# A change to a kernel

A Trainium2 kernel in raw Bass. Each change is traced through the code before it is run; then its result is given, and at the end why.

## The inputs

From the reference program:

~~~python
kernel_name = 'mk_xattn_seq_d1_seqx_r8_1ea554'
~~~

The reference program's inputs, by name, type and shape:

~~~text
x: float32 [32, 56, 512]
ctx_4096: float32 [32, 1500, 512]
mask_BxS2_bf1: bool [32, 1500]
L0_xattn_Wq: float32 [512, 512]
L0_xattn_Wout: float32 [512, 512]
L0_xattn_ln_gamma: float32 [512]
L0_xattn_ln_beta: float32 [512]
~~~

## The kernel

This version passes the check below. Parts that the changes do not touch are left out, as marked.

~~~python
import concourse.bass as bass
from concourse import mybir
from contextlib import ExitStack
F32 = mybir.dt.float32
BF16 = mybir.dt.bfloat16
ALU = mybir.AluOpType
ACT = mybir.ActivationFunctionType
AX_X = mybir.AxisListType.X
BATCH, QUERIES, HIDDEN = 32, 56, 512
CONTEXT, HEADS = 1500, 32
HEAD_DIM = HIDDEN // HEADS
SCALE = float(HEAD_DIM) ** -0.5
LN_EPS = 1e-5
PAIR = 2 * HEAD_DIM
PAIRS = HEADS // 2
PAIR_Q = 2 * QUERIES
# ... lines 17 to 23 stand in the diff
GROUP_AT = [sum(GROUP_PAIRS[:g]) * PAIR_Q for g in range(GROUPS)]
KEY_ROWS = 96
MAX_ROW, MASK_ROW, ROWS = 96, 97, 98
ALL_Q = HEADS * QUERIES
UNITS = 3
# ... lines 29 to 35 stand in the diff
TILES = CHUNKS * PAIRS
FIRST_TILE_SLOT, TILES_PER_SLOT = 3, 6
# ... lines 38 to 43 stand in the diff
    return GROUP_AT[g] + q * PAIR_Q
def positions():
    return sorted(range(PAIRS), key=pair_at)
def build(nc, x, ctx, mask, wq, wout, gamma, beta, out):
    with ExitStack() as stack:
        def sb(name, shape, dt=F32):
            return stack.enter_context(nc.sbuf_tensor(name, shape, dt))
        def sem(name):
            return stack.enter_context(nc.semaphore(name))
        q_all = nc.dram_tensor("q_all", [HIDDEN, BATCH * QUERIES], F32, kind="Internal").ap()
        key_rows = nc.dram_tensor("key_rows", [BATCH, 2, SLOTS * 128], F32, kind="Internal").ap()
        kT = sb("kT", [128, 2, CHUNKS, GROUPS, CHUNK, 128])
        kTb = sb("kTb", [128, 2, GROUPS, CHUNK, 128], BF16)
        k_src = sb("k_src", [128, 2, BLOCKS, CHUNK, GROUPS * PAIR])
# ... lines 58 to 60 left out
        qd = sb("qd", [128, 2, ALL_Q])
        qdb = sb("qdb", [128, ALL_Q], BF16)
        woutT = sb("woutT", [128, KC, HIDDEN])
        ident = sb("ident", [128, 128])
        ones = sb("ones", [128, 64])
        block_of = sb("block_of", [128, 8])
        own_head = sb("own_head", [128, 4])
        tile_max = sb("tile_max", [128, CHUNKS, PAIRS])
        neg_max = sb("neg_max", [128, PAIRS])
        neg_maxT = sb("neg_maxT", [16, PAIR_Q])
        head_sel = sb("head_sel", [128, KC, QUERIES])
        den_sel = sb("den_sel", [128, KC, QUERIES])
        den_inv = sb("den_inv", [128, KC, QUERIES])
# ... lines 74 to 95 stand in the diff
        den_acc = ps[:, 6:8, :].rearrange("p b n -> p (b n)").rearrange("p (r n) -> p r n", r=KC)
        aux = [ps[:, 6, :], ps[:, 7, :]]
        x_landed = [sem(f"x_landed{i}") for i in range(TQ)]
        w_landed = [sem("wq_landed"), sem("wout_landed")]
        gb_landed = sem("gb_landed")
        mask_landed = sem("mask_landed")
        rows_ready = sem("rows_ready")
# ... lines 103 to 109 stand in the diff
        pro_filled = sem("pro_filled")
        pro_drained = sem("pro_drained")
        q_stored = [sem(f"q_stored{i}") for i in range(TQ)]
        src_landed = [sem("src_landed0"), sem("src_landed1")]
        kT_turned = sem("kT_turned")
        rows_landed = [sem("rows_landed0"), sem("rows_landed1")]
        v_landed = [sem(f"v_landed{c}") for c in range(CHUNKS)]
# ... lines 117 to 125 left out
        unit_scored = sem("unit_scored")
# ... lines 127 to 139 left out
        def nth(per, bt, extra):
            return bt[0] * (2 * per) + (per * bt[1] + extra)
        def nonzero(count):
            return not isinstance(count, int) or count > 0
        def after(bt, n):
            return (bt[0], bt[1] + n)
        def row0(ap2, bt, size):
# ... lines 147 to 177 stand in the diff
            here = bass.ds(bt[0] * (2 * QUERIES) + bt[1] * QUERIES, QUERIES)
            for q in range(3):
                for e in range(2):
                    r0, at = 32 * q + HEAD_DIM * e, q * PAIR_Q + e * QUERIES
                    for g0, g1 in ((0, 4), (4, 6)):
                        if g0 >= QUAD_PAIRS[q]:
                            continue
                        w = GROUP_PAIRS[g0] * PAIR_Q
                        dst = qd[r0:r0 + HEAD_DIM, p, GROUP_AT[g0]:GROUP_AT[g0] + (g1 - g0) * w]
                        dst = dst.rearrange("p (g n) -> p g n", g=g1 - g0)[:, :, at:at + QUERIES]
                        sp.dma_start(dst, src[e][:, 6 * q + g0:6 * q + g1, here]).then_inc(q_landed[p], 16)
# ... lines 189 to 193 left out
        def turn(dve, bt, c, k):
            n = 3 * bt[1] + c
            if k == 0:
                dve.wait_ge(src_landed[n % 2], bt[0] * (3 * 16 * SRC_DMAS) + 16 * SRC_DMAS * (n // 2 + 1))
                free = nth(UNITS * SLOTS, bt, UNITS * (CHUNK * (c + 1) - 2 * SLOTS))
# ... lines 199 to 205 stand in the diff
        def cast_q(act, bt):
            act.wait_ge(q_landed[bt[1] % 2], bt[0] * (16 * Q_DMAS) + 16 * Q_DMAS * (bt[1] // 2 + 1))
            used = nth(TILES, bt, 0)
            if nonzero(used):
                act.wait_ge(tile_scored, used)
            nc.scalar.copy(qdb[0:KEY_ROWS, :], qd[0:KEY_ROWS, bt[1] % 2, :]).then_inc(qdb_cast, 1)
        def cast_k(act, bt, c, half):
            n = 3 * bt[1] + c
            if half == 0:
                act.wait_ge(kT_turned, nth(CHUNKS, bt, c + 1))
                act.wait_ge(rows_landed[bt[1] % 2], bt[0] * (16 * ROW_DMAS) + 16 * ROW_DMAS * (bt[1] // 2 + 1))
                used = nth(TILES, bt, PAIRS * (c - 1))
                if nonzero(used):
                    act.wait_ge(tile_scored, used)
            gs = slice(3 * half, 3 * half + 3)
            ins = nc.scalar.copy(kTb[0:ROWS, n % 2, gs], kT[0:ROWS, bt[1] % 2, c, gs])
            if half == 1:
                ins.then_inc(kTb_cast, 1)
        def score_tile(pe, bt, i):
            c, at = i // PAIRS, i % PAIRS
            if i == 0:
                pe.wait_ge(qdb_cast, nth(1, bt, 1))
                for s, value in ((den_taken, nth(1, bt, -1)), (max_copied, nth(1, bt, 0))):
                    if nonzero(value):
                        pe.wait_ge(s, value)
                if bt[1] % 2 == 1:
                    if nonzero(bt[0]):
                        pe.wait_ge(result_ready, bt[0])
            if at == 0:
                pe.wait_ge(kTb_cast, nth(CHUNKS, bt, c + 1))
            free = nth(TILES, bt, i - 1)
            if nonzero(free):
                pe.wait_ge(tile_taken, free)
            g = positions()[at] % 6
            n = 3 * bt[1] + c
            nc.tensor.matmul(aux[i % 2][0:PAIR_Q, 0:CHUNK * LANES], qdb[0:ROWS, at * PAIR_Q:(at + 1) * PAIR_Q],
                             kTb[0:ROWS, n % 2, g, :, 0:LANES], start=True, stop=True).then_inc(tile_scored, 1)
        def take_tile(dve, bt, i):
            dve.wait_ge(tile_scored, nth(TILES, bt, i + 1))
            nc.vector.tensor_reduce(tile_max[0:PAIR_Q, i // PAIRS, i % PAIRS:i % PAIRS + 1],
                                    aux[i % 2][0:PAIR_Q, 0:CHUNK * LANES], AX_X, ALU.max).then_inc(tile_taken, 1)
        def take_max(dve, bt):
            dve.wait_ge(tile_taken, nth(TILES, bt, TILES))
            if nonzero(nth(1, bt, 0)):
                dve.wait_ge(max_turned, nth(1, bt, 0))
            nc.vector.tensor_reduce(neg_max[0:PAIR_Q, :], tile_max[0:PAIR_Q].rearrange("p c j -> p j c"),
                                    AX_X, ALU.max, negate=True).then_inc(max_ready, 1)
        def turn_max(pe, bt):
            pe.wait_ge(max_ready, nth(1, bt, 1))
            nc.tensor.transpose(aux[0][0:PAIRS, 0:PAIR_Q], neg_max[0:PAIR_Q, :],
                                ident[0:PAIR_Q, 0:PAIR_Q]).then_inc(max_turned, 1)
        def copy_max(act, bt):
            act.wait_ge(max_turned, nth(1, bt, 1))
# ... lines 259 to 281 stand in the diff
                if nonzero(nth(SLOTS, bt, k - 2)):
                    act.wait_ge(pv_done, nth(SLOTS, bt, k - 2))
                used = nth(SLOTS - 1, bt, max(k - 3, 1) if k >= 3 else k - 2)
                if nonzero(used):
                    act.wait_ge(summed, used)
            act.wait_ge(unit_scored, nth(UNITS * SLOTS, bt, unit + 1))
            w = GROUP_PAIRS[2 * u] * PAIR_Q
            at = GROUP_AT[2 * u]
# ... lines 290 to 310 stand in the diff
            step = b - a
            flat = tile[0:LANES].rearrange("p r n -> p (r n)") if r is not None else tile[0:LANES, :]
            at = a + (ALL_Q * r if r is not None else 0)
            two = flat[:, at:at + step + PAIR_Q]
            return bass.AP(two.tensor, two.offset, [list(two.ap[0]), [step, 2], [1, PAIR_Q]])
        def add_probs(pool, bt, k):
            pool.wait_ge(unit_exped, nth(UNITS * SLOTS, bt, UNITS * (k + 1)))
# ... lines 318 to 320 left out
            else:
                pool.wait_ge(summed, nth(SLOTS - 1, bt, k - 1))
            first = probs[0:LANES, 0, :] if k == 1 else prob_sum[0:LANES, :]
            nc.gpsimd.tensor_tensor(prob_sum[0:LANES, :], first, probs[0:LANES, k % 3, :],
                                    ALU.add).then_inc(summed, 1)
        def score_den(pe, bt):
            pe.wait_ge(summed, nth(SLOTS - 1, bt, SLOTS - 1))
# ... lines 328 to 334 left out
            for u in range(QUADS):
                lo = 64 * (u % 2)
                mm = nc.tensor.matmul(den_acc[lo:lo + 64, u // 2, 0:QUAD_Q], ones[0:LANES, :],
                                      quad(prob_sum, None, u), start=True, stop=True)
            mm.then_inc(den_scored, 1)
        def own_heads(dve, acc, dst, first_step, done):
            for e in range(4):
                src = acc[:, :, QUERIES * e:QUERIES * (e + 1)]
                if e == 0:
                    nc.vector.tensor_scalar(dst[:], src, own_head[:, 0:1], None, ALU.mult).then_inc(own_steps, 1)
                    continue
                dve.wait_ge(own_steps, first_step + e - 1)
                ins = nc.vector.scalar_tensor_tensor(dst[:], src, own_head[:, e:e + 1], dst[:], ALU.mult, ALU.add)
                ins.then_inc(own_steps if e < 3 else done, 1)
        def finish_heads(dve, bt):
            if nonzero(nth(1, bt, 0)):
                dve.wait_ge(attn_ready, nth(1, bt, 0))
            dve.wait_ge(pv_done, nth(SLOTS, bt, SLOTS))
# ... lines 353 to 356 left out
            nc.vector.reciprocal(den_inv[:], den_sel[:]).then_inc(own_steps, 1)
# ... lines 358 to 362 left out
            nc.vector.tensor_tensor(attnT[:, :, at:at + QUERIES], head_sel[:], den_inv[:],
                                    ALU.mult).then_inc(attn_ready, 1)
        def project_out(pe, bt):
            pe.wait_ge(attn_ready, nth(1, bt, 1))
            pe.wait_ge(den_taken, nth(1, bt, 1))
            for c in range(KC):
                mm = nc.tensor.matmul(aux[0][0:PAIR_Q, :], attnT[:, c, :], woutT[:, c, :],
                                      start=(c == 0), stop=(c == KC - 1))
            mm.then_inc(projected, 1)
        def add_residual(dve, i):
# ... lines 373 to 376 left out
            nc.vector.tensor_tensor(result[0:PAIR_Q, :], aux[0][0:PAIR_Q, :], x_res[0:PAIR_Q, :],
                                    ALU.add).then_inc(result_ready, 1)
        x_rows = x.rearrange("(i b) s n -> i (b s) n", b=2)
# ... lines 380 to 389 left out
        def loop(eng, body):
            body(0, first=True, last=False)
            with eng.Fori(1, BATCH // 2 - 1) as i:
                body(i, first=False, last=False)
            body(BATCH // 2 - 1, first=False, last=True)
# ... lines 395 to 453 stand in the diff
                        store_result(sp, i - 1)
                    if not last:
                        sp.wait_ge(kT_turned, nth(CHUNKS, nxt, 2))
                        load_k_src(sp, after(nxt, 1), 0)
                    if not final:
                        sp.wait_ge(pv_done, nth(SLOTS, bt, CHUNK))
                        load_v(sp, nxt, 0)
                    if not last:
                        sp.wait_ge(kT_turned, nth(CHUNKS, nxt, 3))
                        load_k_src(sp, after(nxt, 1), 1)
                    if not final:
                        sp.wait_ge(pv_done, nth(SLOTS, bt, 2 * CHUNK))
                        load_v(sp, nxt, 1)
                        load_max(sp, nxt)
            loop(sp, body)
            store_result(sp, BATCH // 2 - 1)
            sp.wait_ge(result_stored, 16 * (BATCH // 2))
        @block.gpsimd
# ... lines 472 to 500 stand in the diff
                        add_probs(pool, (i, o), k)
# ... lines 502 to 547 stand in the diff
                    final = last and o == 1
                    for k in range(SLOTS):
                        if k == 1 and not (first and o == 0):
                            finish_heads(dve, after(bt, -1))
                        if k == 2 and o == 0 and not first:
# ... lines 553 to 558 left out
                        if 0 <= at < TILES:
                            for t in range(at, at + TILES_PER_SLOT):
                                take_tile(dve, nxt, t)
                        if k == MAX_SLOT - 1:
                            take_max(dve, nxt)
            loop(dve, body)
            finish_heads(dve, (BATCH // 2 - 1, 1))
# ... lines 566 to 602 stand in the diff
                    bt, nxt = (i, o), (i, o + 1)
# ... lines 604 to 614 stand in the diff
                        if k in CASTS and not final:
                            cast_k(act, nxt, CASTS[k], 1)
# ... lines 617 to 657 stand in the diff
                    final = last and o == 1
                    for k in range(SLOTS):
                        at = (k - FIRST_TILE_SLOT) * TILES_PER_SLOT
# ... lines 661 to 705 stand in the diff
    import concourse.bacc as bacc
    from concourse.bass_utils import run_bass_kernel_spmd
    nc = bacc.Bacc("TRN2", target_bir_lowering=False, num_devices=1)
    arrays, args = {}, []
    for name in _INS:
# ... lines 711 to 719 left out
~~~

## The check

Each version is built for the chip and then run in the instruction-level simulator with its race detector on. The run must end, and the outputs must be finite and agree with the reference within bounds. A version can fail by a data race, a semaphore race, a deadlock, NaN or inf, wrong values, a read of memory that it has not written, or a refusal by the build. The simulator fills memory that was never written with NaN and refuses most reads of bytes that still belong to an earlier tile.

## Change 1, to the kernel above

~~~diff
--- before.py
+++ after.py
@@ -17,7 +17,7 @@
 SLOTS, LANES = 12, 125
 CHUNKS, CHUNK = 3, 4
 BLOCKS = 4
-TAIL = LANES - 32 * (BLOCKS - 1)
+TAIL = LANES // BLOCKS
 GROUPS = 6
 QUAD_PAIRS = [6, 6, 4]
 GROUP_PAIRS = [3, 3, 3, 3, 2, 2]
@@ -29,7 +29,6 @@
 QUADS = 8
 QUAD_Q = 4 * QUERIES
 MASKED = 1e38
-X_TILES = BATCH * QUERIES // PAIR_Q
 KC = HIDDEN // 128
 TQ, TQ_TILES = 4, 4
 TQ_COLS = TQ_TILES * PAIR_Q
@@ -38,6 +37,7 @@
 TURNS = {0: [(0, 0), (0, 1), (0, 2), (0, 3)], 2: [(1, 0), (1, 1), (1, 2)], 3: [(1, 3)],
          4: [(2, 0), (2, 1)], 5: [(2, 2), (2, 3)]}
 CASTS = {1: 0, 4: 1, 6: 2}
+QCAST_SLOT = 2
 MAX_SLOT = 11
 def pair_at(j):
     q, g = j // 6, j % 6
@@ -74,22 +74,22 @@
         attnT = sb("attnT", [128, KC, PAIR_Q])
         x_res = sb("x_res", [128, HIDDEN])
         result = sb("result", [128, HIDDEN])
-        stats = sb("stats", [128, X_TILES, 6])
-        mean_var = sb("mean_var", [128, X_TILES, 2])
-        rstd = sb("rstd", [128, X_TILES])
+        stats = sb("stats", [128, TQ, TQ_TILES, 6])
+        mean_var = sb("mean_var", [128, TQ, TQ_TILES, 2])
+        rstd = sb("rstd", [128, TQ, TQ_TILES])
         gb = sb("gb", [128, 2, KC])
         mask_u8 = sb("mask_u8", [BATCH, CONTEXT], mybir.dt.uint8)
-        kT_flat = kT[:].rearrange("p a c g k m -> p (a c g k m)")
-        x_all = kT_flat[:, 0:X_TILES * HIDDEN].rearrange("p (i n) -> p i n", i=X_TILES)
-        xT_at = X_TILES * HIDDEN
-        xT = kT_flat[:, xT_at:xT_at + KC * X_TILES * PAIR_Q].rearrange("p (c n) -> p c n", c=KC)
-        wqT_at = xT_at + KC * X_TILES * PAIR_Q
-        wqT = kT_flat[:, wqT_at:wqT_at + KC * HIDDEN].rearrange("p (c n) -> p c n", c=KC)
+        kT1 = kT[:, 1].rearrange("p c g k m -> p (c g k m)")
+        x_size, xT_size, w_size = TQ_TILES * HIDDEN, KC * TQ_COLS, KC * HIDDEN
+        x_in = kT1[:, 0:2 * x_size].rearrange("p (r i n) -> p r i n", r=2, i=TQ_TILES)
+        xT = kT1[:, 2 * x_size:2 * x_size + 2 * xT_size].rearrange("p (r c n) -> p r c n", r=2, c=KC)
         p_flat = probs[:].rearrange("p r n -> p (r n)")
-        w_nat = p_flat[:, 0:2 * KC * HIDDEN].rearrange("p (w c n) -> p w c n", w=2, c=KC)
+        wq_nat = p_flat[:, 0:w_size].rearrange("p (c n) -> p c n", c=KC)
+        wqT = p_flat[:, w_size:2 * w_size].rearrange("p (c n) -> p c n", c=KC)
+        wout_nat = v[:, 1]
         qT_out = v[:, 2].rearrange("p k n -> p (k n)")[:, 0:KC * TQ_COLS].rearrange("p (c n) -> p c n", c=KC)
         mask_rows = prob_sum[0:BATCH, 0:SLOTS * 128].rearrange("p (k m) -> p k m", k=SLOTS)
-        one_rows = qd[0:BATCH, 0, 0:SLOTS * 128]
+        one_rows = v[0:BATCH, 0].rearrange("p k n -> p (k n)")[:, 0:SLOTS * 128]
         ps = stack.enter_context(nc.psum_tensor("ps", [128, 8, 512], F32))
         score_banks = [ps[:, 0:2, :], ps[:, 2:4, :]]
         head_acc = ps[:, 4:6, :].rearrange("p b n -> p (b n)").rearrange("p (r n) -> p r n", r=KC)
@@ -103,7 +103,8 @@
         rows_stored = sem("rows_stored")
         zeroed = sem("zeroed")
         consts = sem("consts")
-        ln_steps = sem("ln_steps")
+        stats_steps = sem("stats_steps")
+        rstd_ready = sem("rstd_ready")
         var_ready = sem("var_ready")
         std_ready = sem("std_ready")
         x_normed = sem("x_normed")
@@ -147,31 +148,28 @@
             return ap2[bass.ds(bt[0] * 2 + bt[1], size)]
         def load_k_src(sp, bt, c):
             n = 3 * bt[1] + c
-            src = row0(ctx, bt, 1).rearrange("a (m k) n -> m (a k) n", k=SLOTS)
+            rows = row0(ctx, bt, 1)[0, CHUNK * LANES * c:CHUNK * LANES * (c + 1), :]
+            full = rows[0:TAIL * BLOCKS * CHUNK, :].rearrange("(r w) n -> r w n", r=TAIL)
             for q in range(3):
                 w = QUAD_PAIRS[q] * PAIR
                 cols = slice(GROUPS * PAIR * q, GROUPS * PAIR * q + w)
-                for b in range(BLOCKS - 1):
-                    sp.dma_start(k_src[32 * q:32 * q + 32, n % 2, b, :, 0:w],
-                                 src[32 * b:32 * b + 32, CHUNK * c:CHUNK * c + CHUNK, cols]
-                                 ).then_inc(src_landed[n % 2], 16)
-                b = BLOCKS - 1
+                dst = k_src[32 * q:32 * q + 32, n % 2].rearrange("p b k n -> p (b k) n")
                 for lo, hi in ((0, 16), (16, TAIL)):
-                    sp.dma_start(k_src[32 * q + lo:32 * q + hi, n % 2, b, :, 0:w],
-                                 src[32 * b + lo:32 * b + hi, CHUNK * c:CHUNK * c + CHUNK, cols]
-                                 ).then_inc(src_landed[n % 2], 16)
-        SRC_DMAS = 3 * (BLOCKS - 1 + 2)
+                    sp.dma_start(dst[lo:hi, :, 0:w], full[lo:hi, :, cols]).then_inc(src_landed[n % 2], 16)
+                sp.dma_start(dst[TAIL:TAIL + 1, 0:CHUNK, 0:w], rows[TAIL * BLOCKS * CHUNK:, cols].unsqueeze(0)
+                             ).then_inc(src_landed[n % 2], 16)
+        SRC_DMAS = 3 * 3
         def load_v(sp, bt, c):
-            src = row0(ctx, bt, 1).rearrange("a (m k) n -> m (a k) n", k=SLOTS)
+            rows = row0(ctx, bt, 1)[0, CHUNK * LANES * c:CHUNK * LANES * (c + 1), :]
+            src = rows.rearrange("(m k) n -> m k n", k=CHUNK)
             for lo, hi in ((112, LANES), (0, 112)):
-                sp.dma_start(v[lo:hi, c], src[lo:hi, CHUNK * c:CHUNK * c + CHUNK, :]).then_inc(v_landed[c], 16)
+                sp.dma_start(v[lo:hi, c], src[lo:hi]).then_inc(v_landed[c], 16)
         def load_rows(sp, bt):
             src = row0(key_rows, bt, 1).rearrange("a r (c n) -> (a r) c n", c=CHUNKS)
             for c in range(CHUNKS):
-                for g in range(GROUPS):
-                    dst = kT[MAX_ROW:ROWS, bt[1] % 2, c, g].rearrange("p k m -> p (k m)")
-                    sp.dma_start(dst, src[:, c, :]).then_inc(rows_landed[bt[1] % 2], 16)
-        ROW_DMAS = CHUNKS * GROUPS
+                dst = kT[MAX_ROW:ROWS, bt[1] % 2, c].rearrange("p g k m -> p g (k m)")
+                sp.dma_start(dst, src[:, c:c + 1, :].broadcast_to([2, GROUPS, CHUNK * 128])).then_inc(rows_landed[bt[1] % 2], 16)
+        ROW_DMAS = CHUNKS
         def load_q(sp, bt):
             p = bt[1] % 2
             src = q_all.rearrange("(j e d) s -> e d j s", e=2, d=HEAD_DIM)
@@ -199,7 +197,7 @@
                 if nonzero(free):
                     dve.wait_ge(unit_scored, free)
             src = k_src[0:KEY_ROWS, n % 2, :, k, :].rearrange("p b (g n) -> p g b n", g=GROUPS)
-            dst = kT[0:KEY_ROWS, bt[1] % 2, c, :, k, :].rearrange("p g (b n) -> p g b n", b=BLOCKS)
+            dst = kT[0:KEY_ROWS, bt[1] % 2, c, :, k, :].rearrange("p g (r b) -> p g b r", b=BLOCKS)
             ins = nc.vector.transpose(dst, src)
             if k == CHUNK - 1:
                 ins.then_inc(kT_turned, 1)
@@ -259,23 +257,22 @@
             if nonzero(nth(16, bt, 0)):
                 act.wait_ge(max_landed, nth(16, bt, 0))
             nc.scalar.copy(neg_maxT[:, :], aux[0][0:PAIRS, 0:PAIR_Q]).then_inc(max_copied, 1)
-        def score_unit(pe, bt, k, u):
+        def score_group(pe, bt, k, g):
             p, c = bt[1] % 2, k // CHUNK
-            if k == 0 and u == 0:
+            unit = UNITS * k + g // 2
+            if k == 0 and g == 0:
                 pe.wait_ge(max_landed, nth(16, bt, 16))
-            if k % CHUNK == 0 and u == 0:
+            if k % CHUNK == 0 and g == 0:
                 pe.wait_ge(kT_turned, nth(CHUNKS, bt, c + 1))
-            unit = UNITS * k + u
             free = nth(UNITS * SLOTS, bt, unit - 1)
-            if nonzero(free):
+            if g % 2 == 0 and nonzero(free):
                 pe.wait_ge(unit_exped, free)
-            for i in range(2):
-                g = 2 * u + i
-                w = GROUP_PAIRS[g] * PAIR_Q
-                mm = nc.tensor.matmul(score_banks[unit % 2][0:LANES, i, 0:w],
-                                      kT[0:ROWS, p, c, g, k % CHUNK, 0:LANES],
-                                      qd[0:ROWS, p, GROUP_AT[g]:GROUP_AT[g] + w], start=True, stop=True)
-            mm.then_inc(unit_scored, 1)
+            w = GROUP_PAIRS[g] * PAIR_Q
+            mm = nc.tensor.matmul(score_banks[unit % 2][0:LANES, g % 2, 0:w],
+                                  kT[0:ROWS, p, c, g, k % CHUNK, 0:LANES],
+                                  qd[0:ROWS, p, GROUP_AT[g]:GROUP_AT[g] + w], start=True, stop=True)
+            if g % 2 == 1:
+                mm.then_inc(unit_scored, 1)
         def exp_unit(act, bt, k, u):
             unit = UNITS * k + u
             if u == 0:
@@ -290,21 +287,21 @@
             nc.scalar.activation(probs[0:LANES, k % 3, at:at + 2 * w].rearrange("p (b n) -> p b n", b=2),
                                  score_banks[unit % 2][0:LANES, :, 0:w], ACT.Exp, scale=SCALE
                                  ).then_inc(unit_exped, 1)
-        def pv_part(pe, bt, k, half):
+        def pv_part(pe, bt, k, part):
             c = k // CHUNK
-            if half == 0:
+            if part == 0:
                 pe.wait_ge(unit_exped, nth(UNITS * SLOTS, bt, UNITS * (k + 1)))
                 if k % CHUNK == 0:
                     pe.wait_ge(v_landed[c], nth(32, bt, 32))
                 if k == 0 and nonzero(nth(1, bt, 0)):
                     pe.wait_ge(heads_taken, nth(1, bt, 0))
-            for u in range(4 * half, 4 * half + 4):
+            for u in (2 * part, 2 * part + 1):
                 lo = 64 * (u % 2)
                 mm = nc.tensor.matmul(head_acc[lo:lo + 64, u // 2, 0:QUAD_Q],
                                       v[0:LANES, c, k % CHUNK, 64 * u:64 * u + 64],
                                       quad(probs, k % 3, u), start=(k == 0 and (u // 2) % 2 == 0),
                                       stop=(k == SLOTS - 1), skip_group_check=True)
-            if half == 1:
+            if part == 3:
                 mm.then_inc(pv_done, 1)
         def quad(tile, r, u):
             a, b = pair_at(2 * u), pair_at(2 * u + 1)
@@ -395,59 +392,73 @@
         block = stack.enter_context(nc.Block())
         @block.sync
         def _(sp):
-            x_tiles = x_rows.rearrange("i p n -> p i n")
-            sp.dma_start(gb[:, 0, :], gamma.rearrange("(c p) -> p c", p=128),
-                         allow_slow_non_contiguous=True).then_inc(gb_landed, 16)
-            sp.dma_start(gb[:, 1, :], beta.rearrange("(c p) -> p c", p=128),
-                         allow_slow_non_contiguous=True).then_inc(gb_landed, 16)
-            sp.dma_start(w_nat[:, 0], wq.rearrange("(c p) n -> p c n", p=128)).then_inc(w_landed[0], 16)
-            for i in range(TQ):
-                t = slice(TQ_TILES * i, TQ_TILES * (i + 1))
-                sp.dma_start(x_all[0:PAIR_Q, t], x_tiles[:, t]).then_inc(x_landed[i], 16)
+            def load_x(i):
+                src = x_rows.rearrange("i p n -> p i n")[:, TQ_TILES * i:TQ_TILES * (i + 1)]
+                sp.dma_start(x_in[0:PAIR_Q, i % 2], src).then_inc(x_landed[i], 16)
+            def store_q(i):
+                for c in range(KC):
+                    sp.wait_ge(pro_drained, filled_at("q", i, c) + 1)
+                    sp.dma_start(q_all[128 * c:128 * (c + 1), TQ_COLS * i:TQ_COLS * (i + 1)],
+                                 qT_out[:, c, :]).then_inc(q_stored[i], 16)
+            b0 = (0, 0)
+            load_x(0)
+            sp.dma_start(wq_nat, wq.rearrange("(c p) n -> p c n", p=128)).then_inc(w_landed[0], 16)
             sp.dma_start(mask_u8[:, :], mask).then_inc(mask_landed, 16)
-            sp.dma_start(w_nat[:, 1], wout.rearrange("(c p) n -> p c n", p=128)).then_inc(w_landed[1], 16)
-            b0 = (0, 0)
+            load_x(1)
+            for n, weight in enumerate((gamma, beta)):
+                sp.dma_start(gb[:, n, :], weight.rearrange("(c p) -> p c", p=128),
+                             allow_slow_non_contiguous=True).then_inc(gb_landed, 16)
+            sp.dma_start(wout_nat, wout.rearrange("(c p) n -> p c n", p=128)).then_inc(w_landed[1], 16)
             sp.wait_ge(zeroed, 1)
             load_k_src(sp, b0, 0)
-            load_k_src(sp, b0, 1)
-            load_v(sp, b0, 0)
-            load_v(sp, b0, 1)
             sp.wait_ge(rows_ready, 1)
+            sp.wait_ge(consts, ROWS_SET)
             sp.dma_start(key_rows[:, 1, :], mask_rows.rearrange("p k m -> p (k m)")).then_inc(rows_stored, 16)
             sp.dma_start(key_rows[:, 0, :], one_rows).then_inc(rows_stored, 16)
-            for i in range(TQ):
-                for c in range(KC):
-                    sp.wait_ge(pro_drained, Q_UNIT(i, c) + 1)
-                    sp.dma_start(q_all[128 * c:128 * (c + 1), TQ_COLS * i:TQ_COLS * (i + 1)],
-                                 qT_out[:, c, :]).then_inc(q_stored[i], 16)
-            for i in range(TQ):
-                sp.wait_ge(q_stored[i], 16 * KC)
+            sp.wait_ge(zeroed, 2)
+            load_k_src(sp, b0, 1)
             sp.wait_ge(rows_stored, 32)
-            sp.wait_ge(pro_filled, PRO_UNITS)
             load_rows(sp, b0)
-            sp.wait_ge(zeroed, 2)
+            load_v(sp, b0, 0)
+            sp.wait_ge(pro_filled, filled_at("xT", 0, KC - 1) + 1)
+            load_x(2)
+            store_q(0)
+            sp.wait_ge(q_stored[0], 16 * KC)
+            sp.wait_ge(consts, CONSTS)
             load_q(sp, b0)
-            load_v(sp, b0, 2)
+            sp.wait_ge(pro_filled, filled_at("xT", 1, KC - 1) + 1)
+            load_x(3)
+            sp.wait_ge(pro_filled, filled_at("wout", KC - 1, 0) + 1)
+            load_v(sp, b0, 1)
             sp.wait_ge(kT_turned, 1)
             load_k_src(sp, b0, 2)
+            store_q(1)
             sp.wait_ge(kT_turned, 2)
             load_k_src(sp, (0, 1), 0)
+            store_q(2)
             sp.wait_ge(kT_turned, 3)
             load_k_src(sp, (0, 1), 1)
+            store_q(3)
+            for i in range(1, TQ):
+                sp.wait_ge(q_stored[i], 16 * KC)
+            load_v(sp, b0, 2)
             load_max(sp, b0)
+            sp.wait_ge(pro_filled, PRO_UNITS)
             def body(i, first, last):
                 for o in range(2):
                     bt, nxt = (i, o), (i, o + 1)
                     final = last and o == 1
                     if not (first and o == 0):
+                        sp.wait_ge(unit_scored, nth(UNITS * SLOTS, bt, 0))
+                    if not final:
+                        load_q(sp, nxt)
+                        load_rows(sp, nxt)
+                    if not (first and o == 0):
                         sp.wait_ge(pv_done, nth(SLOTS, bt, 0))
                         load_v(sp, bt, 2)
-                        sp.wait_ge(unit_scored, nth(UNITS * SLOTS, bt, 0))
                     if o == 1:
                         load_residual(sp, i)
                     if not final:
-                        load_rows(sp, nxt)
-                        load_q(sp, nxt)
                         sp.wait_ge(kT_turned, nth(CHUNKS, nxt, 1))
                         load_k_src(sp, nxt, 2)
                     if o == 0 and not first:
@@ -472,29 +483,34 @@
         def _(pool):
             nc.gpsimd.memset(ident[:], 0.0).then_inc(consts, 1)
             pool.wait_ge(consts, 1)
-            nc.gpsimd.memset(block_of[:], 1.0).then_inc(consts, 1)
-            pool.wait_ge(consts, 2)
             nc.gpsimd.affine_select(out=ident[:], in_=ident[:], compare_op=ALU.not_equal, fill=1.0, base=0,
                                     pattern=[[-1, 128]], channel_multiplier=1).then_inc(consts, 1)
+            pool.wait_ge(consts, IDENT)
+            nc.gpsimd.memset(mask_rows[:, :, LANES:128], 0.0).then_inc(consts, 1)
             pool.wait_ge(consts, 3)
+            nc.gpsimd.memset(one_rows, 1.0).then_inc(consts, 1)
+            pool.wait_ge(consts, ROWS_SET)
+            nc.gpsimd.memset(qd[0:KEY_ROWS], 0.0).then_inc(consts, 1)
+            pool.wait_ge(consts, 5)
+            nc.gpsimd.memset(qd[MAX_ROW:ROWS], 2.0).then_inc(consts, 1)
+            pool.wait_ge(consts, 6)
+            nc.gpsimd.memset(qdb[MAX_ROW:ROWS, :], 1.0).then_inc(consts, 1)
+            pool.wait_ge(consts, 7)
+            nc.gpsimd.memset(qdb[MAX_ROW:MAX_ROW + 1, :], 0.0).then_inc(consts, 1)
+            pool.wait_ge(consts, 8)
+            nc.gpsimd.memset(ones[:], 1.0).then_inc(consts, 1)
+            pool.wait_ge(consts, 9)
+            nc.gpsimd.memset(block_of[:], 1.0).then_inc(consts, 1)
+            pool.wait_ge(consts, 10)
             nc.gpsimd.affine_select(out=block_of[:], in_=block_of[:], compare_op=ALU.is_ge, fill=0.0, base=0,
                                     pattern=[[-HEAD_DIM, 8]], channel_multiplier=1).then_inc(consts, 1)
-            pool.wait_ge(consts, 4)
+            pool.wait_ge(consts, 11)
             nc.gpsimd.affine_select(out=block_of[:], in_=block_of[:], compare_op=ALU.is_ge, fill=0.0,
                                     base=HEAD_DIM - 1, pattern=[[HEAD_DIM, 8]],
                                     channel_multiplier=-1).then_inc(consts, 1)
-            pool.wait_ge(consts, 5)
+            pool.wait_ge(consts, 12)
             nc.gpsimd.tensor_tensor(own_head[:], block_of[:, 0:4], block_of[:, 4:8], ALU.add).then_inc(consts, 1)
-            pool.wait_ge(consts, 6)
-            nc.gpsimd.memset(ones[:], 1.0).then_inc(consts, 1)
-            pool.wait_ge(consts, 7)
-            pool.wait_ge(rows_stored, 32)
-            nc.gpsimd.memset(qd[MAX_ROW:ROWS], 2.0).then_inc(consts, 1)
-            pool.wait_ge(consts, 8)
-            nc.gpsimd.memset(qdb[MAX_ROW:ROWS, :], 1.0).then_inc(consts, 1)
-            pool.wait_ge(consts, 9)
-            nc.gpsimd.memset(qdb[MAX_ROW:MAX_ROW + 1, :], 0.0).then_inc(consts, 1)
-            pool.wait_ge(consts, 10)
+            pool.wait_ge(consts, CONSTS)
             def body(i, first, last):
                 for o in range(2):
                     for k in range(1, SLOTS):
@@ -502,46 +518,54 @@
             loop(pool, body)
         @block.vector
         def _(dve):
-            nc.vector.memset(k_src[0:KEY_ROWS], 0.0).then_inc(zeroed, 1)
-            nc.vector.memset(mask_rows, 0.0).then_inc(ln_steps, 1)
-            nc.vector.memset(one_rows, 1.0)
-            dve.wait_ge(mask_landed, 16)
-            dve.wait_ge(ln_steps, 1)
-            nc.vector.tensor_scalar(mask_rows[:, :, 0:LANES], mask_u8[:, :].rearrange("p (m k) -> p k m", k=SLOTS),
-                                    MASKED, -MASKED, ALU.mult, ALU.add).then_inc(rows_ready, 1)
-            for i in range(TQ):
+            for r in range(2):
+                ins = nc.vector.memset(k_src[0:KEY_ROWS, r], 0.0)
+                ins.then_inc(zeroed, 1)
+            def statistics(i):
                 dve.wait_ge(x_landed[i], 16)
-                tiles = range(TQ_TILES * i, TQ_TILES * (i + 1))
-                t4 = slice(TQ_TILES * i, TQ_TILES * (i + 1))
-                for t in tiles:
-                    ins = nc.vector.bn_stats(stats[0:PAIR_Q, t, :], x_all[0:PAIR_Q, t, :])
-                ins.then_inc(ln_steps, 1)
-                dve.wait_ge(ln_steps, 4 * i + 2)
-                for t in tiles:
-                    ins = nc.vector.bn_aggr(mean_var[0:PAIR_Q, t, :], stats[0:PAIR_Q, t, :])
-                ins.then_inc(ln_steps, 1)
-                dve.wait_ge(ln_steps, 4 * i + 3)
-                nc.vector.tensor_scalar(rstd[0:PAIR_Q, t4], mean_var[0:PAIR_Q, t4, 1], LN_EPS, None,
+                for t in range(TQ_TILES):
+                    ins = nc.vector.bn_stats(stats[0:PAIR_Q, i, t, :], x_in[0:PAIR_Q, i % 2, t, :])
+                ins.then_inc(stats_steps, 1)
+                dve.wait_ge(stats_steps, 2 * i + 1)
+                for t in range(TQ_TILES):
+                    ins = nc.vector.bn_aggr(mean_var[0:PAIR_Q, i, t, :], stats[0:PAIR_Q, i, t, :])
+                ins.then_inc(stats_steps, 1)
+                dve.wait_ge(stats_steps, 2 * i + 2)
+                nc.vector.tensor_scalar(rstd[0:PAIR_Q, i], mean_var[0:PAIR_Q, i, :, 1], LN_EPS, None,
                                         ALU.add).then_inc(var_ready, 1)
+            def normalise(i):
                 dve.wait_ge(std_ready, i + 1)
-                nc.vector.reciprocal(rstd[0:PAIR_Q, t4], rstd[0:PAIR_Q, t4]).then_inc(ln_steps, 1)
-                dve.wait_ge(ln_steps, 4 * i + 4)
-                for t in tiles:
-                    ins = nc.vector.tensor_scalar(x_all[0:PAIR_Q, t, :], x_all[0:PAIR_Q, t, :],
-                                                  mean_var[0:PAIR_Q, t, 0:1], rstd[0:PAIR_Q, t:t + 1],
+                nc.vector.reciprocal(rstd[0:PAIR_Q, i], rstd[0:PAIR_Q, i]).then_inc(rstd_ready, 1)
+                dve.wait_ge(rstd_ready, i + 1)
+                for t in range(TQ_TILES):
+                    ins = nc.vector.tensor_scalar(x_in[0:PAIR_Q, i % 2, t, :], x_in[0:PAIR_Q, i % 2, t, :],
+                                                  mean_var[0:PAIR_Q, i, t, 0:1], rstd[0:PAIR_Q, i, t:t + 1],
                                                   ALU.subtract, ALU.mult)
                 ins.then_inc(x_normed, 1)
-                nc.vector.memset(stats[0:PAIR_Q, 0, 0:1], 0.0).then_inc(ln_steps, 1)
-            dve.wait_ge(rows_stored, 32)
-            nc.vector.memset(qd[0:KEY_ROWS], 0.0).then_inc(zeroed, 1)
+            b0 = (0, 0)
+            statistics(0)
+            dve.wait_ge(mask_landed, 16)
+            mask_in = mask_u8[:, :].rearrange("p (c m k) -> p c k m", c=CHUNKS, k=CHUNK)
+            nc.vector.tensor_scalar(mask_rows[:, :, 0:LANES].rearrange("p (c k) m -> p c k m", c=CHUNKS), mask_in,
+                                    MASKED, -MASKED, ALU.mult, ALU.add).then_inc(rows_ready, 1)
+            normalise(0)
+            statistics(1)
+            normalise(1)
+            for k in range(CHUNK):
+                turn(dve, b0, 0, k)
+            statistics(2)
+            normalise(2)
+            for k in range(CHUNK):
+                turn(dve, b0, 1, k)
+            statistics(3)
+            normalise(3)
+            for t in range(TILES):
+                if t == PAIRS // 2:
+                    for k in range(CHUNK):
+                        turn(dve, b0, 2, k)
+                take_tile(dve, b0, t)
+            take_max(dve, b0)
             dve.wait_ge(pro_filled, PRO_UNITS)
-            b0 = (0, 0)
-            for c in range(CHUNKS):
-                for k in range(CHUNK):
-                    turn(dve, b0, c, k)
-                for t in range(PAIRS):
-                    take_tile(dve, b0, PAIRS * c + t)
-            take_max(dve, b0)
             def body(i, first, last):
                 for o in range(2):
                     bt, nxt = (i, o), (i, o + 1)
@@ -566,37 +590,35 @@
             add_residual(dve, BATCH // 2 - 1)
         @block.scalar
         def _(act):
-            def drain(unit, dst, scale=None, bias=None):
+            b0 = (0, 0)
+            for kind, a, b in PRO_PLAN:
+                if kind == "std":
+                    act.wait_ge(var_ready, a + 1)
+                    nc.scalar.activation(rstd[0:PAIR_Q, a], rstd[0:PAIR_Q, a], ACT.Sqrt).then_inc(std_ready, 1)
+                    continue
+                if kind == "casts":
+                    if a == 0:
+                        act.wait_ge(consts, CONSTS)
+                        cast_q(act, b0)
+                    cast_k(act, b0, a, 0)
+                    cast_k(act, b0, a, 1)
+                    continue
+                unit = filled_at(kind, a, b)
                 act.wait_ge(pro_filled, unit + 1)
-                src = ps[:, unit % 8, 0:dst.shape[-1]]
-                if scale is None:
-                    nc.scalar.copy(dst, src).then_inc(pro_drained, 1)
-                else:
-                    nc.scalar.activation(dst, src, ACT.Identity, bias=bias, scale=scale).then_inc(pro_drained, 1)
-            for kind, a, b in PRO_PLAN:
-                unit = _FILLS.index((kind, a, b)) if kind != "std" else None
+                src = ps[:, unit % PRO_BANKS, :]
                 if kind == "wq":
-                    drain(unit, wqT[:, a, :])
+                    nc.scalar.copy(wqT[:, a, :], src).then_inc(pro_drained, 1)
                 elif kind == "wout":
-                    drain(unit, woutT[:, a, :])
+                    nc.scalar.copy(woutT[:, a, :], src).then_inc(pro_drained, 1)
                 elif kind == "xT":
                     if b == 0:
                         act.wait_ge(gb_landed, 32)
-                    drain(unit, xT[:, b, TQ_COLS * a:TQ_COLS * (a + 1)], gb[:, 0, b:b + 1], gb[:, 1, b:b + 1])
-                elif kind == "q":
+                    nc.scalar.activation(xT[:, a % 2, b, :], src[:, 0:TQ_COLS], ACT.Identity, bias=gb[:, 1, b:b + 1],
+                                         scale=gb[:, 0, b:b + 1]).then_inc(pro_drained, 1)
+                else:
                     if a >= 1:
                         act.wait_ge(q_stored[a - 1], 16 * KC)
-                    drain(unit, qT_out[:, b, :])
-                else:
-                    act.wait_ge(var_ready, a + 1)
-                    t4 = slice(TQ_TILES * a, TQ_TILES * (a + 1))
-                    nc.scalar.activation(rstd[0:PAIR_Q, t4], rstd[0:PAIR_Q, t4], ACT.Sqrt).then_inc(std_ready, 1)
-            b0 = (0, 0)
-            act.wait_ge(consts, 10)
-            cast_q(act, b0)
-            for c in range(CHUNKS):
-                cast_k(act, b0, c, 0)
-                cast_k(act, b0, c, 1)
+                    nc.scalar.copy(qT_out[:, b, :], src[:, 0:TQ_COLS]).then_inc(pro_drained, 1)
             copy_max(act, b0)
             def body(i, first, last):
                 for o in range(2):
@@ -604,11 +626,11 @@
                     final = last and o == 1
                     for k in range(SLOTS):
                         exp_unit(act, bt, k, 0)
-                        if k == 1 and not final:
+                        if k == QCAST_SLOT and not final:
                             cast_q(act, nxt)
-                        exp_unit(act, bt, k, 1)
                         if k == MAX_SLOT and not final:
                             copy_max(act, nxt)
+                        exp_unit(act, bt, k, 1)
                         if k in CASTS and not final:
                             cast_k(act, nxt, CASTS[k], 0)
                         exp_unit(act, bt, k, 2)
@@ -617,41 +639,41 @@
             loop(act, body)
         @block.tensor
         def _(pe):
-            pe.wait_ge(consts, 10)
-            n = 0
+            b0 = (0, 0)
+            pe.wait_ge(consts, IDENT)
             for kind, a, b in PRO_PLAN:
-                if kind == "std":
+                if kind in ("std", "casts"):
                     continue
-                if n >= 8:
-                    pe.wait_ge(pro_drained, n - 7)
-                bank = ps[:, n % 8, :]
+                unit = filled_at(kind, a, b)
+                if unit >= PRO_BANKS:
+                    pe.wait_ge(pro_drained, unit - PRO_BANKS + 1)
+                bank = ps[:, unit % PRO_BANKS, :]
                 if kind in ("wq", "wout"):
-                    which = 0 if kind == "wq" else 1
-                    pe.wait_ge(w_landed[which], 16)
+                    w, landed = (wq_nat, w_landed[0]) if kind == "wq" else (wout_nat, w_landed[1])
+                    pe.wait_ge(landed, 16)
                     for c in range(KC):
-                        mm = nc.tensor.transpose(bank[:, 128 * c:128 * (c + 1)],
-                                                 w_nat[:, which, c, 128 * a:128 * (a + 1)], ident[:, :])
+                        mm = nc.tensor.transpose(bank[:, 128 * c:128 * (c + 1)], w[:, c, 128 * a:128 * (a + 1)],
+                                                 ident[:, :])
                 elif kind == "xT":
-                    if b == 0:
-                        pe.wait_ge(x_normed, a + 1)
+                    pe.wait_ge(x_normed, a + 1)
                     for t in range(TQ_TILES):
                         mm = nc.tensor.transpose(bank[:, PAIR_Q * t:PAIR_Q * (t + 1)],
-                                                 x_all[0:PAIR_Q, TQ_TILES * a + t, 128 * b:128 * (b + 1)],
+                                                 x_in[0:PAIR_Q, a % 2, t, 128 * b:128 * (b + 1)],
                                                  ident[0:PAIR_Q, 0:PAIR_Q])
                 else:
                     if b == 0:
-                        pe.wait_ge(pro_drained, XT_UNIT(a, KC - 1) + 1)
+                        pe.wait_ge(pro_drained, filled_at("xT", a, KC - 1) + 1)
                     for c in range(KC):
                         mm = nc.tensor.matmul(bank[:, 0:TQ_COLS], wqT[:, c, 128 * b:128 * (b + 1)],
-                                              xT[:, c, TQ_COLS * a:TQ_COLS * (a + 1)],
-                                              start=(c == 0), stop=(c == KC - 1))
+                                              xT[:, a % 2, c, :], start=(c == 0), stop=(c == KC - 1))
+                        if c == KC - 1:
+                            mm.then_inc(pro_filled, 1)
+                        if a >= 1:
+                            score_tile(pe, b0, PAIRS * (a - 1) + KC * b + c)
+                    continue
                 mm.then_inc(pro_filled, 1)
-                n += 1
+            turn_max(pe, b0)
             pe.wait_ge(pro_drained, PRO_UNITS)
-            b0 = (0, 0)
-            for t in range(TILES):
-                score_tile(pe, b0, t)
-            turn_max(pe, b0)
             def body(i, first, last):
                 for o in range(2):
                     bt, nxt, prev = (i, o), (i, o + 1), (i, o - 1)
@@ -661,45 +683,43 @@
                         tiles = list(range(at, at + TILES_PER_SLOT)) if 0 <= at < TILES and not final else []
                         pv = (bt, k - 1) if k > 0 else (prev, SLOTS - 1)
                         has_pv = k > 0 or not (first and o == 0)
-                        score_unit(pe, bt, k, 0)
-                        for t in tiles[0:2]:
-                            score_tile(pe, nxt, t)
-                        if has_pv:
-                            pv_part(pe, pv[0], pv[1], 0)
-                        score_unit(pe, bt, k, 1)
-                        for t in tiles[2:4]:
-                            score_tile(pe, nxt, t)
-                        if k == MAX_SLOT and not final:
-                            turn_max(pe, nxt)
-                        if has_pv:
-                            pv_part(pe, pv[0], pv[1], 1)
-                        score_unit(pe, bt, k, 2)
-                        for t in tiles[4:6]:
-                            score_tile(pe, nxt, t)
+                        for what, n in SLOT_ORDER:
+                            if what == "scores":
+                                score_group(pe, bt, k, n)
+                            elif what == "tile" and tiles:
+                                score_tile(pe, nxt, tiles[n])
+                            elif what == "pv" and has_pv:
+                                pv_part(pe, pv[0], pv[1], n)
+                            elif what == "max" and k == MAX_SLOT and not final:
+                                turn_max(pe, nxt)
                         if k == 0 and not (first and o == 0):
                             score_den(pe, prev)
                         if k == 2 and o == 0 and not first:
                             project_out(pe, prev)
             loop(pe, body)
             end = (BATCH // 2 - 1, 1)
-            pv_part(pe, end, SLOTS - 1, 0)
-            pv_part(pe, end, SLOTS - 1, 1)
+            for part in range(4):
+                pv_part(pe, end, SLOTS - 1, part)
             score_den(pe, end)
             project_out(pe, end)
+SLOT_ORDER = [("scores", 0), ("tile", 0), ("scores", 1), ("pv", 0), ("tile", 1), ("pv", 1), ("max", 0),
+              ("scores", 2), ("tile", 2), ("scores", 3), ("pv", 2), ("tile", 3), ("pv", 3), ("scores", 4),
+              ("tile", 4), ("scores", 5), ("tile", 5)]
 def _plan():
-    plan = [("wq", c, 0) for c in range(KC)] + [("std", 0, 0)] + [("xT", 0, c) for c in range(KC)]
-    for i in range(TQ):
-        if i + 1 < TQ:
-            plan += [("std", i + 1, 0)] + [("xT", i + 1, c) for c in range(KC)]
-        plan += [("q", i, c) for c in range(KC)]
-    return plan + [("wout", c, 0) for c in range(KC)]
+    plan = [("std", 0, 0)] + [("wq", c, 0) for c in range(KC)] + [("xT", 0, c) for c in range(KC)]
+    plan += [("std", 1, 0)] + [("q", 0, c) for c in range(KC)] + [("wout", c, 0) for c in range(KC)]
+    for i in range(1, TQ):
+        plan += [("xT", i, c) for c in range(KC)]
+        plan += [("std", i + 1, 0)] if i + 1 < TQ else []
+        plan += [("casts", i - 1, 0)] + [("q", i, c) for c in range(KC)]
+    return plan
 PRO_PLAN = _plan()
-_FILLS = [p for p in PRO_PLAN if p[0] != "std"]
-PRO_UNITS = len(_FILLS)
-def XT_UNIT(i, c):
-    return _FILLS.index(("xT", i, c))
-def Q_UNIT(i, c):
-    return _FILLS.index(("q", i, c))
+PRO_FILLS = [p for p in PRO_PLAN if p[0] not in ("std", "casts")]
+PRO_UNITS = len(PRO_FILLS)
+PRO_BANKS = 6
+IDENT, ROWS_SET, CONSTS = 2, 4, 13
+def filled_at(kind, a, b):
+    return PRO_FILLS.index((kind, a, b))
 _INS = ["x", "ctx_4096", "mask_BxS2_bf1", "L0_xattn_Wq", "L0_xattn_Wout", "L0_xattn_ln_gamma", "L0_xattn_ln_beta"]
 def kernel(**inputs):
     import numpy as np
~~~

### Trace

1. Hunks in order.
 - TAIL becomes 125 // 4 = 31.
 - X_TILES is dropped and QCAST_SLOT = 2 is added.
 - `stats`, `mean_var` and `rstd` become [128, 4, 4, ...]. `x_in` and `xT` move to kT page 1, two slots each. `wq_nat` and `wqT` go to `probs`, `wout_nat` to v[:,1], `one_rows` to v[0:32,0].
 - `ln_steps` splits into `stats_steps` and `rstd_ready`.
 - `load_k_src`, `load_v` and `load_rows` are re-indexed; SRC_DMAS = 9 and ROW_DMAS = 3.
 - The destination of `turn` becomes "(r b)".
 - `score_unit` becomes `score_group`, and `pv_part` runs in quarters.
 - The prologues of sync, pool, vector, scalar and tensor are interleaved. PRO_BANKS = 6, and score tiles sit between the q matmuls.
 - PE slots follow SLOT_ORDER, with a new plan and new constants.

2. Key mapping. In a chunk, `full` takes 31*16 = 496 rows, row 16r + w, with w = 4b + k. That is 4(4r + b) + k, so lane m = 4r + b. The "(r b)" destination writes m = 4r + b. The tail holds rows 496..499 at r = 31, b = 0, giving m = 124 with shape [1, 4, w] on both sides. `load_v` puts row 4m + k at lane m, slot k. The mask uses "(c m k)" with 3*125*4 = 1500. All three agree. Each `load_k_src` issues 3*(2+1) = 9 DMAs, as the constant says, and `load_rows` issues 3.

3. Views. x_in is 2*2048 = 4096 and xT is 2*1792 = 3584, a sum of 7680 of the 9216 elements in a kT page. Two weights take 4096 of 5376 in `probs`, as before. `one_rows` needs 1536 of the 2048 in v[:,0]. Everything fits.

4. Pool constants. ident gives 1 and 2 (IDENT). The mask_rows tail gives 3 and one_rows 4 (ROWS_SET). The qd pair gives 5 and 6, the qdb pair 7 and 8, ones 9, block_of 10 to 12, own_head 13 (CONSTS). The counts match. SP stores the key rows after `rows_ready` 1 and `consts` 4, so both pieces of mask_rows are written. `load_v(sp, b0, 0)` overwrites one_rows only after `sp.wait_ge(rows_stored, 32)`.

5. Fill numbering from `_plan`: wq 0-3, xT0 4-7, q0 8-11, wout 12-15, xT1 16-19, q1 20-23, xT2 24-27, q2 28-31, xT3 32-35, q3 36-39, so PRO_UNITS = 40. The fills use banks 0-5 and the score tiles banks 6 and 7, so a tile and a fill never share a bank. Is x_in slot 0 overwritten early? `load_x(2)` waits for pro_filled 8, when all xT0 transposes are complete. Slot 1 waits for 20. Likewise `load_v(sp, b0, 1)` over wout_nat waits for 16. Those reuses are ordered.

6. Do the prologue waits get through the first round? DVE runs statistics(0), the mask, then normalise(0) on std_ready 1, which ACT gives first in the plan. PE does wq and xT0, and ACT drains them. ACT std 1 then needs var_ready 2 from statistics(1), which needs only x_landed[1]. q0, wout and xT1 fill and drain. SP passes rows_ready, zeroed 2, rows_stored 32 and pro_filled 8, then loads x(2), stores q(0) and loads q for b0. Nothing blocks.

7. Second round. DVE: turn chunk 0 (kT_turned 1), statistics(2), then normalise(2), which waits for std_ready 3. ACT after xT1 runs ("std", 2), so this passes. ACT then runs ("casts", 0): q_landed[0], kT_turned 1 and rows_landed[0] all arrive, so qdb_cast = 1 and kTb_cast = 1. SP passes pro_filled 20 and issues load_x(3). DVE turns chunk 1, does statistics(3) and increments var_ready to 4, then enters normalise(3): `dve.wait_ge(std_ready, i + 1)` with i = 3, that is std_ready >= 4.

8. Who gives std_ready its fourth increment? Only ACT's ("std", 3). In `_plan`, iteration i = 1 appends xT1, std 2, casts 0, q1. Iteration i = 2 appends xT2, std 3, casts 1, q2. ACT handles the plan in order, so before std 3 it must drain q1 (units 20-23) and xT2 (units 24-27). Each drain begins with `act.wait_ge(pro_filled, unit + 1)`, and the first is pro_filled >= 21.

9. Can PE deliver unit 20? In the q branch with a = 1, b = 0, the loop over c runs: matmul c = 0, then `score_tile(pe, b0, 0)`; matmul c = 1, then tile 1; matmul c = 2, then tile 2; matmul c = 3 with `mm.then_inc(pro_filled, 1)`.
 - Tile 0: free = nth(48, (0,0), -1) = -1, no wait.
 - Tile 1: free = 0, no wait.
 - Tile 2: free = 1, so `pe.wait_ge(tile_taken, free)` asks for tile_taken >= 1.
 The increment of pro_filled for unit 20 comes after this wait in PE's program.

10. Who increments tile_taken? Only `take_tile`. In the vector prologue its first call stands in `for t in range(TILES)`, after `normalise(3)`. The whole replaced prologue of that block is printed, and no earlier take_tile appears. So PE waits for DVE's take_tile(0); DVE waits in normalise(3) for std_ready 4; ACT waits at q(1, 0) for pro_filled 21; PE has not issued the fourth matmul. The cycle is closed.

11. Does any buffering break it? Waits on one engine's stream hold the following instructions. The PE reorder window pulls only LDWEIGHTS ahead of matmuls, and MATMULs stay in program order, as the Trainium skill's TensorE page states. The needed increment belongs to a matmul behind the wait. SP is meanwhile in store_q(1) waiting for pro_drained 21, and supplies none of the three counts. The hang holds on every schedule.

12. Remaining places, briefly. In the main loop's SLOT_ORDER, `score_group` waits for unit_exped only at even g, and unit_scored increments at odd g, so it counts three per slot. `pv_part` parts 0-3 cover u 0-7, with start at u//2 of 0 and 2 on k = 0, as before. `load_q(nxt)` waits for unit_scored of the previous batch before overwriting its page. cast_q at slot 2 precedes tile 0 at slot 3. None of this is reached.

13. Could something fail earlier? The transpose with a stride of 4 in its destination and the broadcast source of `load_rows` are the operands a builder might refuse. Both keep matching shapes, and a DMA source may repeat, by the Trainium skill's DMA page. No unordered access was found before the stall. The certain fault is the three-engine cycle among PE at tile 2, DVE at normalise(3) and ACT at q(1, 0). The forecast is a deadlock in the prologue.

Verdict before the run: it deadlocks (chance of passing: 3 in 100).

### Result

The version deadlocked.

~~~text
DeadlockException: Deadlock detected!
simulate(): machine quiescent with 53 timeline(s) still parked — deadlock:
  core 0 I-1272: parked on SemWait { wait: SyncWait { sync_type: semaphore, id: 115, ant_name: Some("std_ready"), wait_mode: sem_ge_imm, wait_value: Some(4), wait_reg: None }, receive_overhead_ns: 7 }
  core 0 I-127: parked on SemWait { wait: SyncWait { sync_type: semaphore, id: 118, ant_name: Some("pro_drained"), wait_mode: sem_ge_imm, wait_value: Some(21), wait_reg: None }, receive_overhead_ns: 0 }
  core 0 I-2436: parked on SemWait { wait: SyncWait { sync_type: semaphore, id: 117, ant_name: Some("pro_filled"), wait_mode: sem_ge_imm, wait_value: Some(21), wait_reg: None }, receive_overhead_ns: 4 }
[cut]
~~~

## Trying a fix

Steps 8 to 10 found this cycle: DVE holds `std_ready` 4, ACT holds `pro_filled` 21, and SP's `pro_drained` 21 follows; PE's entry is cut. The repair must issue ("std", 3) before q1; moving it in `_plan` keeps the tiles interleaved.

~~~diff
--- before.py
+++ after.py
@@ -711,5 +711,5 @@
     for i in range(1, TQ):
         plan += [("xT", i, c) for c in range(KC)]
-        plan += [("std", i + 1, 0)] if i + 1 < TQ else []
+        plan += [("std", n, 0) for n in range(2, TQ)] if i == 1 else []
         plan += [("casts", i - 1, 0)] + [("q", i, c) for c in range(KC)]
     return plan
~~~

ACT now waits for `var_ready` 4 before casts 0. That needs `load_x(3)`, which needs `pro_filled` 20 and `q_stored[0]`, and chunk 1 of `turn`; none needs q1 or the casts. DVE then passes `normalise(3)` and takes tiles while PE fills q1. Fill numbers stay the same, since "std" is no fill. The risk is a fault hidden behind the stall, in the prologue's later reuse of buffers, the new main-loop order or the left-out lines. Chance of passing: 82 in 100.

The patched version passed the check.

The run confirms that the cycle is gone and that no second fault lay behind it in the check; the patched version was not run on a chip. The patch cures the fault and keeps the interleaved tiles. It adds some order: `("casts", 0, 0)` now also waits for `var_ready` 4, giving up the freedom to cast before `statistics(3)`. Placing `("std", 3, 0)` between casts 0 and q1 would be another place, untested. The "must" above is too strong: the cycle can also be cut on DVE, for instance by taking tiles 0 to 15 before `normalise(3)`.

## Why change 1 failed

The deciding rule comes from the code: each engine's stream halts at a wait that nothing meets, and here each release stands behind another engine's wait. Before the change, all `score_tile` calls followed every prologue fill, so no fill or drain depended on a taken tile. The Trainium skill's page on debugging hangs names unsatisfiable semaphore waits as a cause, so a chip would hang too.

The trace in hindsight. Steps 9 and 10 decided it, with step 8 for the ACT side, and they hold. The recounts hold too: q(1, 0) is unit 20, so its fill and drain give 21; `nth(48, (0, 0), 1)` is 1 for tile 2; PRO_UNITS is 40.

Step 3's sizes of `probs` and `v` rest on left-out lines. The first run already settled step 13's doubt about the build, since it got as far as the simulator: the transposed destination and the broadcast source were accepted. The passing run reached the main loop of step 12, and the race detector reported nothing about the buffer reuse of steps 4 and 5.

To carry over. When a change interleaves tile work with an engine's fills, find each backpressure wait that now stands before a fill (here tile 2 has the first) and check that the release it asks for does not stand behind a wait, on any engine, that depends on that fill or a later one.
